# Two stacked LoRA residual layers folded into one fp32r hi/lo-split matrix, hand-synchronised across five engines in raw Bass

A Trainium2 kernel in raw Bass, reviewed for correctness before it was run.

## The reference

~~~python
import numpy as np
import jax
import jax.numpy as jnp
def _softmax(x, axis=-1):
    return jax.nn.softmax(x, axis=axis)
def _gelu(x):
    return jax.nn.gelu(x, approximate=True)
def _silu(x):
    return jax.nn.silu(x)
def _sigmoid(x):
    return jax.nn.sigmoid(x)
def _layernorm(x, axis=-1, eps=1e-05):
    m = jnp.mean(x, axis=axis, keepdims=True)
    v = jnp.var(x, axis=axis, keepdims=True)
    return (x - m) / jnp.sqrt(v + eps)
def _scatter_add(tgt, idx, src, axis=0):
    return tgt.at[idx].add(src)
def _segment_sum(src, seg, n):
    return jax.ops.segment_sum(src, seg, n)
kernel_name = 'mk_cond_resid_d2_seqx_r4_ffe75e'
def setup_inputs(seed: int=0):
    np.random.seed(seed)
    _w = jnp.asarray
    def _rec_inputs():
        import jax
        import jax.numpy as jnp
        _rk = jax.random.key(seed)
        x = -0.000125 + 0.9999 * jax.random.normal(jax.random.fold_in(_rk, 1), (8, 256, 1024), jnp.float32)
        _lenS = 256 - jax.random.randint(jax.random.fold_in(_rk, 7), (8,), 0, max(1, 256 // 4) + 1, jnp.int32)
        _lenS2 = 256 - jax.random.randint(jax.random.fold_in(_rk, 8), (8,), 0, max(1, 256 // 4) + 1, jnp.int32)
        itok_B_0_2 = jax.random.randint(jax.random.fold_in(_rk, 11), (8,), 0, 3, jnp.int32)
        itok_B_0_23 = jax.random.randint(jax.random.fold_in(_rk, 12), (8,), 0, 24, jnp.int32)
        return (x, itok_B_0_2, itok_B_0_23)
    x, itok_B_0_2, itok_B_0_23 = _rec_inputs()
    def _L0_cond_setup():
        import jax, jax.numpy as jnp
        import numpy as np
        B, S, D_IN, D_OUT = (4, 512, 1024, 1024)
        R, NUM_LABELERS = (32, 5)
        LORA_SCALING = 16 / 32
        key = jax.random.key(seed)
        k1, k2, k3, k4, k5 = jax.random.split(key, 5)
        x = jax.random.normal(k1, (B, S, D_IN), dtype=jnp.float32)
        labeler_index = jax.random.randint(k2, (B,), 0, NUM_LABELERS, dtype=jnp.int64)
        W = jax.random.normal(k3, (D_OUT, D_IN), dtype=jnp.float32) * 0.02
        lora_A = jax.random.normal(k4, (NUM_LABELERS, D_IN, R), dtype=jnp.float32) * 0.02
        lora_B_w = jax.random.normal(k5, (D_OUT, R), dtype=jnp.float32) * 0.02
        return {'x': x, 'labeler_index': labeler_index, 'W': W, 'lora_A': lora_A, 'lora_B_w': lora_B_w}
    _L0_cond_all = _L0_cond_setup()
    _L0_cond_in = {k: v for k, v in _L0_cond_all.items() if k in ('W', 'lora_A', 'lora_B_w')}
    del _L0_cond_all
    def _L1_cond_setup():
        import jax, jax.numpy as jnp
        import numpy as np
        R = 16
        ALPHA = 32
        SCALING = ALPHA / R
        SLOTS = 32
        IN_F = 1024
        OUT_F = 1024
        B, T = (8, 256)
        key = jax.random.key(seed)
        k1, k2, k3, k4, k5, k6 = jax.random.split(key, 6)
        x = jax.random.normal(k1, (B, T, IN_F), dtype=jnp.float32)
        adapter_mapping = jax.random.randint(k2, (B,), 0, SLOTS, dtype=jnp.int32)
        W = jax.random.normal(k3, (OUT_F, IN_F), dtype=jnp.float32) * 0.02
        b = jax.random.normal(k4, (OUT_F,), dtype=jnp.float32) * 0.02
        lora_As = jax.random.normal(k5, (SLOTS, IN_F, R), dtype=jnp.float32) * 0.02
        lora_Bs = jax.random.normal(k6, (SLOTS, R, OUT_F), dtype=jnp.float32) * 0.02
        return {'x': x, 'adapter_mapping': adapter_mapping, 'W': W, 'b': b, 'lora_As': lora_As, 'lora_Bs': lora_Bs}
    _L1_cond_all = _L1_cond_setup()
    _L1_cond_in = {k: v for k, v in _L1_cond_all.items() if k in ('W', 'b', 'lora_As', 'lora_Bs')}
    del _L1_cond_all
    return {'x': x, 'itok_B_0_2': itok_B_0_2, 'itok_B_0_23': itok_B_0_23, 'L0_cond_W': _L0_cond_in['W'], 'L0_cond_lora_A': _L0_cond_in['lora_A'], 'L0_cond_lora_B_w': _L0_cond_in['lora_B_w'], 'L1_cond_W': _L1_cond_in['W'], 'L1_cond_b': _L1_cond_in['b'], 'L1_cond_lora_As': _L1_cond_in['lora_As'], 'L1_cond_lora_Bs': _L1_cond_in['lora_Bs']}
def reference(x, itok_B_0_2, itok_B_0_23, L0_cond_W, L0_cond_lora_A, L0_cond_lora_B_w, L1_cond_W, L1_cond_b, L1_cond_lora_As, L1_cond_lora_Bs):
    import jax
    import jax.numpy as jnp
    def _L0_cond_ref(x, labeler_index, W, lora_A, lora_B_w):
        import jax, jax.numpy as jnp
        import numpy as np
        B, S, D_IN, D_OUT = (4, 512, 1024, 1024)
        R, NUM_LABELERS = (32, 5)
        LORA_SCALING = 16 / 32
        base = jnp.einsum('bsi,oi->bso', x, W)
        labelers_A = lora_A[labeler_index]
        low = jnp.einsum('bsi,bir->bsr', x, labelers_A)
        delta = jnp.einsum('bsr,or->bso', low, lora_B_w) * LORA_SCALING
        return base + delta
    def _L1_cond_ref(x, adapter_mapping, W, b, lora_As, lora_Bs):
        import jax, jax.numpy as jnp
        import numpy as np
        R = 16
        ALPHA = 32
        SCALING = ALPHA / R
        SLOTS = 32
        IN_F = 1024
        OUT_F = 1024
        B, T = (8, 256)
        base_out = jnp.einsum('bti,oi->bto', x, W) + b
        A = lora_As[adapter_mapping]
        Bm = lora_Bs[adapter_mapping]
        lora_h = jnp.einsum('bti,bir->btr', x, A)
        lora_out = jnp.einsum('btr,bro->bto', lora_h, Bm)
        return base_out + lora_out * SCALING
    x = x + _L0_cond_ref(x, itok_B_0_2, L0_cond_W, L0_cond_lora_A, L0_cond_lora_B_w)
    x = x + _L1_cond_ref(x, itok_B_0_23, L1_cond_W, L1_cond_b, L1_cond_lora_As, L1_cond_lora_Bs)
    return x
_drawn_inputs = setup_inputs
def setup_inputs(seed=0):
    import zlib
    import numpy as np
    out = dict(_drawn_inputs(seed))
    spreads = {}
    factors = {'L1_cond_b': 5.047}
    for name, (base, spread) in spreads.items():
        noise = np.random.default_rng([zlib.crc32(name.encode()), seed]).standard_normal(out[name].shape)
        drawn = base * np.exp(spread * noise) if base else spread * noise
        out[name] = jnp.asarray(drawn.astype(out[name].dtype))
    for name, factor in factors.items():
        out[name] = (out[name] * factor).astype(out[name].dtype)
    return out
~~~

## The kernel

A first version; none has passed the check yet.

The kernel folds (I+W0ᵀ)(I+W1ᵀ) once into a 1024×1024 matrix and reduces both adapters and the bias to 48 extra columns and one small right-hand matrix per batch. Every fp32 operand is split into a float32r high part and a remainder, so that three fp32r passes give nearly fp32 accuracy. The weight load and fold phase shares SBUF and PSUM with the per-token phase through overlays. Beside the DMA semaphores, one counting semaphore per compute engine, indexed by named program positions, orders everything.

~~~python
from contextlib import ExitStack
import concourse.bass as bass
from concourse import mybir
ACT = mybir.ActivationFunctionType
ALU = mybir.AluOpType
BF16 = mybir.dt.bfloat16
F32 = mybir.dt.float32
F32R = mybir.dt.float32r
I32 = mybir.dt.int32
B, T, D, RA, RB, NL, NS = 8, 256, 1024, 32, 16, 5, 32
S0, S1 = 0.5, 2.0
K = D // 128
NT = B * 2
U = RA + RB
CH = 280
MBW = 512 + 2 * U
RW = 2 * D + U
NWARM = 8
class Order:
    def __init__(self, names):
        self.names = list(names)
        self.at = {n: i + 1 for i, n in enumerate(self.names)}
        assert len(self.at) == len(self.names)
def split_pieces(m):
    return [(0, 256), (256, 512), (512, 1024)] if m == 0 else [(0, 1024)]
def early_loads():
    out = []
    for m in range(K):
        out.append(("C0", m, 0))
        for p in range(len(split_pieces(m))):
            out.append(("A", m, p))
        if m == 2:
            out.append(("B0", 0, 0))
        if m == 4:
            out.append(("A1", 0, 0))
        if m >= 4:
            out.append(("C1", 2 * (m - 4), 0))
            out.append(("C1", 2 * (m - 4) + 1, 0))
    out.append(("B1", 0, 0))
    return out
def lora_kernel(nc, xT, w0, w1T, la, lb, las, lbs, bias, i0, i1, out):
    LOADS = early_loads()
    pe_names = (
        [("P1", i) for i in range(K)] + [("GT", c) for c in range(3)] + [("BP", c) for c in range(2)]
        + [("TR", j) for j in range(2)] + [("TB", g, c) for g in range(2) for c in range(2)]
        + [("P2s", m) for m in range(K - 1)] + [("P2", i) for i in range(K)]
    )
    for t in range(NT):
        pe_names += [("U", t), ("UT", t), ("Z1", t), ("Z2", t)]
    pe_at = Order(pe_names).at
    act_prog, dve_prog = [], []
    for kind, m, p in LOADS:
        if kind == "A":
            lo, hi = split_pieces(m)[p]
            if lo <= 128 * m < hi:
                dve_prog.append(("I", kind, m))
        if (kind == "C0" and m < 4) or (kind == "C1" and m >= 4):
            dve_prog.append(("I", kind, m))
        act_prog.append(("H", kind, m, p))
        if kind == "B0":
            act_prog.append(("ZB",))
        dve_prog.append(("L", kind, m, p))
        if kind == "B0":
            dve_prog.append(("LB",))
    for i in range(K):
        act_prog.append(("MH", 0, i))
        dve_prog.append(("ML", 0, i))
    dve_prog += [("TM",)]
    act_prog += [("TMH",), ("GTS", 0), ("GTS", 1)]
    dve_prog += [("TML",), ("GTS", 2)]
    for c in range(2):
        act_prog.append(("BT", c))
        dve_prog.append(("BR", c))
    act_prog += [("BQ", 1), ("BQ", 2), ("BQ", 3)]
    for j in range(2):
        act_prog.append(("GH", j))
        dve_prog.append(("GL", j))
    for g in range(2):
        for c in range(2):
            dve_prog.append(("RG", g, c))
    for g in range(2):
        act_prog.append(("RH", g))
        dve_prog.append(("RL", g))
    act_prog.append(("bH",))
    dve_prog.append(("bL",))
    for h in range(2):
        act_prog.append(("xH", 0, h))
        dve_prog.append(("xL", 0, h))
    def slots(b):
        act_prog.extend([("aH", b), ("gH", b)])
        dve_prog.extend([("aL", b), ("gL", b)])
    slots(0)
    slots(1)
    for i in range(K):
        act_prog.append(("MH", 1, i))
        dve_prog.append(("ML", 1, i))
    for t in range(NT):
        b, h = divmod(t, 2)
        act_prog += [("UH", t), ("ST", t)]
        dve_prog += [("UL", t)]
        if b + 1 < B:
            act_prog.append(("xH", b + 1, h))
            dve_prog.append(("xL", b + 1, h))
            if h == 0 and b >= 1:
                slots(b + 1)
        dve_prog += [("zU", t), ("zO", t)]
        act_prog += [("zF", t)]
        if t == NT - 1:
            dve_prog.append(("zG", t))
    act_at, dve_at = Order(act_prog).at, Order(dve_prog).at
    P2BANK = [3, 4, 1, 2, 5, 6, 7, 0]
    SETS = [(3, 4, 1), (2, 5, 6)]
    TBANK = [7, 0]
    ctx = ExitStack()
    with ctx:
        sem = lambda n: ctx.enter_context(nc.semaphore(n))
        base = -(-nc.sbuf_base // 64) * 64
        arena = ctx.enter_context(nc.sbuf_tensor("arena", [128, (nc.sbuf_usable_end - base) // 4 - 16], F32))
        used = [0]
        def at(name, shape, dt, offset):
            return nc.alloc_sbuf_tensor_at(name, [128] + shape, dt, offset=base + offset)
        def region(size):
            o = used[0]
            used[0] += size
            return o
        ABLK, CBLK = 2144 * 4, 4096
        oA = region(K * ABLK)
        oC1 = region(K * CBLK)
        oCM = region(2 * K * MBW * 4)
        oMA = region(2 * K * 512 * 4)
        oRG = region(16384)
        oB1 = region(8192)
        oGHL = region(8192)
        oS = region(3072)
        oID = region(512)
        oMK = region(64)
        oUS = region(1024)
        assert base + used[0] <= nc.sbuf_usable_end
        A = at("A", [K, 2144], F32R, oA)
        C1 = at("C1", [K, 2, 512], F32R, oC1)
        C0 = at("C0", [K, 2, 512], F32R, oCM)
        MB = at("MB", [2, K, MBW], F32R, oCM)
        gts = at("gts", [D], F32, oCM + 32768)
        ZB = at("ZB", [K, 64], F32R, oCM + 32768 + 4096)
        Rg = at("Rg", [2, D], F32, oCM)
        Brep = at("Brep", [D], F32, oCM + 8192)
        Bt = at("Bt", [D], F32, oCM + 12288)
        braw = at("braw", [D], F32, oCM + 16384)
        bHL = at("bHL", [2, D], F32R, oCM + 20480)
        MA = at("MA", [2, K, 512], F32R, oMA)
        rawA = [at(f"rawA{i}", [D], F32, oMA + 4096 * i) for i in range(4)]
        rawC = [at(f"rawC{i}", [512], F32, oMA + 16384 + 2048 * i) for i in range(4)]
        rawB0 = at("rawB0", [K, RA], F32, oMA + 24576)
        rawA1 = at("rawA1", [B, K, RB], F32, oMA + 25600)
        RG = at("RG", [2, 2, D], F32R, oRG)
        A1 = at("A1", [2, K, B * RB], F32R, oRG)
        rawB1 = at("rawB1", [D], F32, oRG + 8192)
        B1 = at("B1", [2, D], F32R, oB1)
        G = at("G", [2, K, B * RB], F32R, oGHL)
        warm = at("warm", [512], BF16, oGHL)
        Tm = at("Tm", [B, RA], F32, oS)
        THL = at("THL", [2, B, RA], F32R, oS + 1024)
        rawA0 = [at(f"rawA0{i}", [K, RA], F32, oS + 1024 * i) for i in range(2)]
        ST = [at(f"ST{i}", [128], F32R, oS + 2048 + 512 * i) for i in range(2)]
        ident = at("ident", [128], F32, oID)
        mask = at("mask", [B], F32, oMK)
        US = [at(f"US{i}", [128], F32R, oUS + 512 * i) for i in range(2)]
        XHL = [at(f"XHL{i}", [2, K, T], F32R, oA + ABLK * 3 * i) for i in range(2)]
        xraw = [at(f"xraw{i}", [K, T], F32, oA + ABLK * (3 * i + 2)) for i in range(2)]
        zo = [at(f"zo{i}", [D], F32, oA + ABLK * 6 + 4096 * i) for i in range(4)]
        R = [at(f"R{i}", [RW], F32R, oC1 + CBLK * 3 * i) for i in range(2)]
        bank = [ctx.enter_context(nc.psum_tensor(f"bank{i}", [128, 512], F32)) for i in range(8)]
        s_pe, s_act, s_dve = sem("s_pe"), sem("s_act"), sem("s_dve")
        s_pool = sem("s_pool")
        d_A = [sem(f"d_A{i}") for i in range(4)]
        d_A0p = [sem(f"d_A0p{i}") for i in range(3)]
        d_C = [sem(f"d_C{i}") for i in range(4)]
        d_B0, d_A1, d_B1, d_bias = sem("d_lb"), sem("d_las"), sem("d_lbs"), sem("d_bias")
        d_x = [sem(f"d_x{i}") for i in range(2)]
        d_a0 = [sem(f"d_a0{i}") for i in range(2)]
        d_R = [sem(f"d_R{i}") for i in range(2)]
        d_z = [sem(f"d_z{i}") for i in range(4)]
        pool_at = Order(["warm", "id0", "ident", "mk0", "mk1", "mask", "zb", "us0", "us1", "R0", "R1"]).at
        c_index = {}
        for kind, m, _ in LOADS:
            if kind in ("C0", "C1"):
                c_index[kind, m] = len(c_index)
        c_order = sorted(c_index, key=c_index.get)
        def last_a(m):
            return len(split_pieces(m)) - 1
        R_DMAS = {b: (80 if b < 2 else 64) for b in range(B)}
        def r_ready(b):
            return sum(R_DMAS[c] for c in range(b % 2, b + 1, 2))
        block = ctx.enter_context(nc.Block())
        @block.gpsimd
        def _(eng):
            eng.memset(warm[:, :], 0.0).then_inc(s_pool, 1)
            eng.memset(ident[:, :], 0.0).then_inc(s_pool, 1)
            eng.wait_ge(s_pool, pool_at["id0"])
            eng.affine_select(out=ident[:, :], in_=ident[:, :], compare_op=ALU.not_equal, fill=1.0, base=0,
                              pattern=[[-1, 128]], channel_multiplier=1).then_inc(s_pool, 1)
            eng.memset(mask[:, :], S0).then_inc(s_pool, 1)
            eng.wait_ge(s_pool, pool_at["mk0"])
            eng.affine_select(out=mask[:, :], in_=mask[:, :], compare_op=ALU.is_ge, fill=0.0, base=0,
                              pattern=[[-RB, B]], channel_multiplier=1).then_inc(s_pool, 1)
            eng.wait_ge(s_pool, pool_at["mk1"])
            eng.affine_select(out=mask[:, :], in_=mask[:, :], compare_op=ALU.is_ge, fill=0.0, base=RB - 1,
                              pattern=[[RB, B]], channel_multiplier=-1).then_inc(s_pool, 1)
            eng.memset(ZB[:, :, 0:RA].bitcast(F32), 0.0).then_inc(s_pool, 1)
            for i in range(2):
                eng.memset(US[i][:, 0:U].bitcast(F32), 0.0)
                eng.memset(US[i][:, U:U + 1].bitcast(F32), 1.0)
                eng.memset(US[i][:, U + 1:128].bitcast(F32), 0.0).then_inc(s_pool, 1)
            for i in range(2):
                eng.wait_ge(s_pe, pe_at["P2s", 3 * i + 2])
                eng.memset(R[i][:, :].bitcast(F32), 0.0).then_inc(s_pool, 1)
        @block.sync
        def _(eng):
            def load(kind, m, p):
                if kind == "A":
                    lo, hi = split_pieces(m)[p]
                    if m >= 4:
                        eng.wait_ge(s_dve, dve_at["L", "A", m - 4, last_a(m - 4)])
                    s = d_A0p[p] if m == 0 else d_A[m % 4]
                    eng.dma_start(rawA[m % 4][:, lo:hi], w0[128 * m:128 * (m + 1), lo:hi]).then_inc(s, 16)
                elif kind in ("C0", "C1"):
                    n = c_index[kind, m]
                    if n >= 4:
                        k0, m0 = c_order[n - 4]
                        eng.wait_ge(s_dve, dve_at["L", k0, m0, 0])
                    o = 512 * (kind == "C1")
                    eng.dma_start(rawC[n % 4][:, :], w1T[128 * m:128 * (m + 1), o:o + 512]).then_inc(d_C[n % 4], 16)
                elif kind == "B0":
                    eng.dma_start(rawB0[:, :, :], lb).then_inc(d_B0, 16)
                elif kind == "A1":
                    for b in range(B):
                        eng.dma_start(rawA1[:, b, :, :], las[bass.ds(ia1[b], 1), :, :, :].rearrange(
                            "o p k r -> p (o k) r")).then_inc(d_A1, 16)
                elif kind == "B1":
                    for b in range(B):
                        eng.dma_start(rawB1[RB * b:RB * (b + 1), :], lbs[bass.ds(ia1[b], 1), :, :].rearrange(
                            "o r n -> (o r) n")).then_inc(d_B1, 16)
            ia0, ia1 = [], []
            for n, (kind, m, p) in enumerate(LOADS):
                if kind == "A1":
                    for b in range(B):
                        ia1.append(eng.value_load(i1[0:1, b:b + 1], min_val=0, max_val=NS - 1))
                load(kind, m, p)
            for b in range(B):
                ia0.append(eng.value_load(i0[0:1, b:b + 1], min_val=0, max_val=NL - 1))
            def load_a0(b):
                if b >= 2:
                    eng.wait_ge(s_dve, dve_at["aL", b - 2])
                eng.dma_start(rawA0[b % 2][:, :, :], la[bass.ds(ia0[b], 1), :, :, :].rearrange(
                    "o p k r -> p (o k) r")).then_inc(d_a0[b % 2], 16)
            def load_x(b):
                if b >= 2:
                    eng.wait_ge(s_dve, dve_at["xL", b - 2, 1])
                eng.dma_start(xraw[b % 2][:, :, :], xT[b]).then_inc(d_x[b % 2], 16)
            def load_r(b):
                g, q = divmod(b, 4)
                s = d_R[b % 2]
                def move(o, i):
                    eng.dma_start(o.bitcast(F32), i.bitcast(F32)).then_inc(s, 16)
                if b < 2:
                    eng.wait_ge(s_pool, pool_at[f"R{b}"])
                    move(R[b % 2][48:49, 0:2 * D], bHL[0:1, :, :].rearrange("p a n -> p (a n)"))
                else:
                    eng.wait_ge(s_pe, pe_at["Z2", 2 * (b - 2) + 1])
                u = RG[32 * q:32 * q + 32, g, :, :]
                v = B1[RB * b:RB * (b + 1), :, :]
                move(R[b % 2][0:32, 0:2 * D], u.rearrange("p a n -> p (a n)"))
                move(R[b % 2][64:96, 0:D], u[:, 0, :])
                move(R[b % 2][32:48, 0:2 * D], v.rearrange("p a n -> p (a n)"))
                move(R[b % 2][96:112, 0:D], v[:, 0, :])
            def store(t):
                if t < NT - 1:
                    eng.wait_ge(s_act, act_at["zF", t])
                    eng.wait_ge(s_dve, dve_at["zO", t])
                    eng.dma_start(out[128 * t:128 * (t + 1), :], zo[t % 4][:, :]).then_inc(d_z[t % 4], 16)
                else:
                    eng.wait_ge(s_dve, dve_at["zO", t])
                    eng.dma_start(out[128 * t:128 * (t + 1), 512:D], zo[t % 4][:, 512:D]).then_inc(d_z[t % 4], 16)
                    eng.wait_ge(s_act, act_at["zF", t])
                    eng.wait_ge(s_dve, dve_at["zG", t])
                    eng.dma_start(out[128 * t:128 * (t + 1), 0:512], zo[t % 4][:, 0:512]).then_inc(d_z[t % 4], 16)
            eng.wait_ge(s_pe, pe_at["BP", 1])
            eng.dma_start(braw[0:1, :], bias).then_inc(d_bias, 16)
            eng.wait_ge(s_pe, pe_at["TB", 1, 1])
            load_a0(0)
            load_a0(1)
            eng.wait_ge(s_pe, pe_at["P2s", 2])
            load_x(0)
            eng.wait_ge(s_act, act_at["bH",])
            eng.wait_ge(s_dve, dve_at["bL",])
            load_r(0)
            eng.wait_ge(s_pe, pe_at["P2s", 5])
            load_x(1)
            load_r(1)
            for t in range(NT):
                b, h = divmod(t, 2)
                if t >= 1:
                    store(t - 1)
                if h == 0 and b >= 1 and b + 1 < B:
                    load_r(b + 1)
                if h == 0 and b + 2 < B:
                    load_a0(b + 2)
                    load_x(b + 2)
            store(NT - 1)
            for i in range(4):
                eng.wait_ge(d_z[i], 16 * (NT // 4 + (i == (NT - 1) % 4)))
        def parts(kind, m, p):
            if kind == "A":
                lo, hi = split_pieces(m)[p]
                s, v = (d_A0p[p], 16) if m == 0 else (d_A[m % 4], 16 * (m // 4 + (m % 4 != 0)))
                return rawA[m % 4][:, lo:hi], A[:, m, lo:hi], A[:, m, 1088 + lo:1088 + hi], s, v
            if kind in ("C0", "C1"):
                n = c_index[kind, m]
                c = C0 if kind == "C0" else C1
                return rawC[n % 4][:, :], c[:, m, 0, :], c[:, m, 1, :], d_C[n % 4], 16 * (n // 4 + 1)
            if kind == "B0":
                return rawB0[:, :, :], A[:, :, D:D + RA], A[:, :, D + RA:D + 2 * RA], d_B0, 16
            if kind == "A1":
                h, l = (A1[:, x, :, :].rearrange("p k (b r) -> p b k r", b=B) for x in range(2))
                return rawA1[:, :, :, :], h, l, d_A1, 16 * B
            return rawB1[:, :], B1[:, 0, :], B1[:, 1, :], d_B1, 16 * B
        def slot(b, x):
            o = 0 if b % 2 == 0 else U + 512
            return MB[:, x, :, o:o + RA], MB[:, x, :, o + RA:o + U]
        def u_cols(t):
            o = 0 if (t // 2) % 2 == 0 else CH - U
            return slice(o, o + U)
        def z_cols(t):
            if (t // 2) % 2 == 0:
                return slice(U, CH), slice(512, 744), slice(744, D)
            return slice(0, CH - U), slice(792, D), slice(512, 792)
        @block.scalar
        def _(eng):
            def copy(o, i, scale=1.0):
                return eng.activation(o, i, ACT.Copy, scale=scale)
            for op in act_prog:
                k = op[0]
                if k == "H":
                    _, kind, m, p = op
                    raw, h, _, s, v = parts(kind, m, p)
                    eng.wait_ge(s, v)
                    if ("I", kind, m) in dve_at:
                        lo, hi = split_pieces(m)[p] if kind == "A" else (0, 512)
                        if kind != "A" or lo <= 128 * m < hi:
                            eng.wait_ge(s_dve, dve_at["I", kind, m])
                    ins = copy(h, raw, S1 if kind == "B1" else 1.0)
                elif k == "ZB":
                    eng.wait_ge(s_pool, pool_at["zb"])
                    ins = copy(ZB[:, :, RA:2 * RA], rawB0[:, :, :])
                elif k == "MH":
                    _, c, i = op
                    if c == 0:
                        eng.wait_ge(s_pe, pe_at["P1", i])
                        if i == 0:
                            eng.wait_ge(s_dve, dve_at["L", *LOADS[-1]])
                        ins = copy(MA[:, 0, i, :], bank[i][:, :])
                    else:
                        eng.wait_ge(s_pe, pe_at["P2", i])
                        ins = copy(MB[:, 0, i, U:U + 512], bank[P2BANK[i]][:, :])
                elif k == "TMH":
                    eng.wait_ge(s_dve, dve_at["TM",])
                    ins = copy(THL[:, 0, :, :], Tm[:, :, :])
                elif k == "GTS":
                    c = op[1]
                    eng.wait_ge(s_pe, pe_at["GT", c])
                    ins = copy(gts[:, 352 * c:352 * (c + 1)], bank[c][:, 0:352])
                elif k == "BT":
                    c = op[1]
                    eng.wait_ge(s_pe, pe_at["BP", 1])
                    ins = copy(Bt[0:32, 512 * c:512 * (c + 1)], bank[3 + c][32:64, :], S0)
                elif k == "BQ":
                    q = op[1]
                    eng.wait_ge(s_dve, dve_at["BR", 1])
                    ins = copy(Brep[32 * q:32 * q + 32, :], Brep[0:32, :])
                elif k == "GH":
                    j = op[1]
                    eng.wait_ge(s_pe, pe_at["TR", j])
                    ins = copy(G[:, 0, 4 * j:4 * j + 4, :].rearrange("p k n -> p (k n)"), bank[1 + j][:, :])
                elif k == "RH":
                    g = op[1]
                    eng.wait_ge(s_dve, dve_at["RG", g, 1])
                    ins = copy(RG[:, g, 0, :], Rg[:, g, :])
                elif k == "bH":
                    eng.wait_ge(d_bias, 16)
                    ins = copy(bHL[0:1, 0, :], braw[0:1, :])
                elif k == "xH":
                    _, b, h = op
                    if h == 0:
                        eng.wait_ge(d_x[b % 2], 16 * (b // 2 + 1))
                    if b >= 2:
                        eng.wait_ge(s_pe, pe_at["Z2", 2 * (b - 2) + h])
                    elif b == 1:
                        eng.wait_ge(s_pe, pe_at["P2s", 4])
                    ins = copy(XHL[b % 2][:, 0, :, 128 * h:128 * (h + 1)], xraw[b % 2][:, :, 128 * h:128 * (h + 1)])
                elif k == "aH":
                    b = op[1]
                    eng.wait_ge(d_a0[b % 2], 16 * (b // 2 + 1))
                    if b >= 2:
                        eng.wait_ge(s_pe, pe_at["U", 2 * (b - 2) + 1])
                    else:
                        eng.wait_ge(d_R[0], r_ready(0))
                        eng.wait_ge(d_R[1], r_ready(1))
                        eng.wait_ge(s_dve, dve_at["RL", 1])
                    ins = copy(slot(b, 0)[0], rawA0[b % 2][:, :, :])
                elif k == "gH":
                    b = op[1]
                    ins = copy(slot(b, 0)[1], G[:, 0, :, RB * b:RB * (b + 1)].bitcast(F32))
                elif k == "UH":
                    t = op[1]
                    eng.wait_ge(s_pe, pe_at["U", t])
                    if t >= 2:
                        eng.wait_ge(s_pe, pe_at["UT", t - 2])
                    elif t == 0:
                        eng.wait_ge(s_pool, pool_at["us1"])
                    ins = copy(US[t % 2][:, 0:U], bank[SETS[t % 2][0]][:, u_cols(t)])
                elif k == "ST":
                    t = op[1]
                    eng.wait_ge(s_pe, pe_at["UT", t])
                    if t >= 2:
                        eng.wait_ge(s_pe, pe_at["Z2", t - 2])
                    ins = copy(ST[t % 2][:, :], bank[TBANK[t % 2]][:, 0:128])
                elif k == "zF":
                    t = op[1]
                    eng.wait_ge(s_pe, pe_at["Z2", t])
                    if t >= 4:
                        eng.wait_ge(d_z[t % 4], 16 * (t // 4))
                    w = 256 if t == NT - 1 else 512
                    ins = copy(zo[t % 4][:, 0:w], bank[SETS[t % 2][2]][:, 0:w])
                ins.then_inc(s_act, 1)
        @block.vector
        def _(eng):
            def rest(o, i, h):
                return eng.tensor_tensor(o, i, h.bitcast(F32), ALU.subtract)
            eye = ident[:, :]
            for op in dve_prog:
                k = op[0]
                if k == "I":
                    _, kind, m = op
                    p = 0
                    if kind == "A":
                        p = [n for n, (lo, hi) in enumerate(split_pieces(m)) if lo <= 128 * m < hi][0]
                    raw, _, _, s, v = parts(kind, m, p)
                    o = (128 * m - (split_pieces(m)[p][0] if kind == "A" else 0)) % (D if kind == "A" else 512)
                    eng.wait_ge(s, v)
                    eng.wait_ge(s_pool, pool_at["ident"])
                    ins = eng.tensor_tensor(raw[:, o:o + 128], raw[:, o:o + 128], eye, ALU.add)
                elif k == "L":
                    _, kind, m, p = op
                    raw, h, l, s, v = parts(kind, m, p)
                    eng.wait_ge(s_act, act_at["H", kind, m, p])
                    if kind == "B1":
                        ins = eng.scalar_tensor_tensor(out=l, in0=raw, scalar=S1, in1=h.bitcast(F32),
                                                       op0=ALU.mult, op1=ALU.subtract)
                    else:
                        ins = rest(l, raw, h)
                elif k == "LB":
                    ins = rest(A[:, :, 1088 + D:1088 + D + RA], rawB0[:, :, :], A[:, :, D:D + RA])
                elif k == "ML":
                    _, c, i = op
                    eng.wait_ge(s_act, act_at["MH", c, i])
                    if c == 0:
                        ins = rest(MA[:, 1, i, :], bank[i][:, :], MA[:, 0, i, :])
                    else:
                        ins = rest(MB[:, 1, i, U:U + 512], bank[P2BANK[i]][:, :], MB[:, 0, i, U:U + 512])
                elif k == "TM":
                    eng.wait_ge(s_pe, pe_at["GT", 2])
                    eng.wait_ge(s_pool, pool_at["mask"])
                    ins = eng.tensor_tensor(Tm[:, :, :], bank[2][:, 320:352].unsqueeze(1).to_broadcast([128, B, RA]),
                                            mask[:, :].unsqueeze(2).to_broadcast([128, B, RA]), ALU.mult)
                elif k == "TML":
                    eng.wait_ge(s_act, act_at["TMH",])
                    ins = rest(THL[:, 1, :, :], Tm[:, :, :], THL[:, 0, :, :])
                elif k == "GTS":
                    ins = eng.tensor_copy(gts[:, 704:D], bank[2][:, 0:320])
                elif k == "BR":
                    c = op[1]
                    eng.wait_ge(s_act, act_at["BT", c])
                    ins = eng.scalar_tensor_tensor(out=Brep[0:32, 512 * c:512 * (c + 1)], in0=bank[3 + c][0:32, :],
                                                   scalar=S0, in1=Bt[0:32, 512 * c:512 * (c + 1)],
                                                   op0=ALU.mult, op1=ALU.add)
                elif k == "GL":
                    j = op[1]
                    eng.wait_ge(s_act, act_at["GH", j])
                    v = [G[:, x, 4 * j:4 * j + 4, :].rearrange("p k n -> p (k n)") for x in range(2)]
                    ins = rest(v[1], bank[1 + j][:, :], v[0])
                elif k == "RG":
                    _, g, c = op
                    eng.wait_ge(s_pe, pe_at["TB", g, c])
                    eng.wait_ge(s_act, act_at["BQ", 3])
                    ins = eng.tensor_tensor(Rg[:, g, 512 * c:512 * (c + 1)], bank[(5 + 2 * g + c) % 8][:, :],
                                            Brep[:, 512 * c:512 * (c + 1)], ALU.add)
                elif k == "RL":
                    g = op[1]
                    eng.wait_ge(s_act, act_at["RH", g])
                    ins = rest(RG[:, g, 1, :], Rg[:, g, :], RG[:, g, 0, :])
                elif k == "bL":
                    eng.wait_ge(s_act, act_at["bH",])
                    ins = rest(bHL[0:1, 1, :], braw[0:1, :], bHL[0:1, 0, :])
                elif k == "xL":
                    _, b, h = op
                    eng.wait_ge(s_act, act_at["xH", b, h])
                    c = slice(128 * h, 128 * (h + 1))
                    ins = rest(XHL[b % 2][:, 1, :, c], xraw[b % 2][:, :, c], XHL[b % 2][:, 0, :, c])
                elif k == "aL":
                    b = op[1]
                    eng.wait_ge(s_act, act_at["aH", b])
                    ins = rest(slot(b, 1)[0], rawA0[b % 2][:, :, :], slot(b, 0)[0])
                elif k == "gL":
                    b = op[1]
                    ins = eng.tensor_copy(slot(b, 1)[1], G[:, 1, :, RB * b:RB * (b + 1)].bitcast(F32))
                elif k == "UL":
                    t = op[1]
                    eng.wait_ge(s_act, act_at["UH", t])
                    ins = rest(US[t % 2][:, 64:64 + U], bank[SETS[t % 2][0]][:, u_cols(t)], US[t % 2][:, 0:U])
                elif k in ("zU", "zO"):
                    t = op[1]
                    eng.wait_ge(s_pe, pe_at["Z1", t])
                    if t >= 4:
                        eng.wait_ge(d_z[t % 4], 16 * (t // 4))
                    src, du, do = z_cols(t)
                    if k == "zU":
                        ins = eng.tensor_copy(zo[t % 4][:, du], bank[SETS[t % 2][0]][:, src])
                    else:
                        ins = eng.tensor_copy(zo[t % 4][:, do], bank[SETS[t % 2][1]][:, 0:CH])
                elif k == "zG":
                    t = op[1]
                    eng.wait_ge(s_act, act_at["zF", t])
                    ins = eng.tensor_copy(zo[t % 4][:, 256:512], bank[SETS[t % 2][2]][:, 256:512])
                ins.then_inc(s_dve, 1)
        @block.tensor
        def _(eng):
            mm = eng.matmul
            signals = []
            def done(ins, *name):
                signals.append(name)
                ins.then_inc(s_pe, 1)
            eng.wait_ge(s_pool, pool_at["warm"])
            for _ in range(NWARM):
                mm(bank[7][:, :], warm[:, 0:128], warm[:, :], start=True, stop=True)
            AH = lambda m, lo, hi: A[:, m, lo:hi]
            AL = lambda m, lo, hi: A[:, m, 1088 + lo:1088 + hi]
            for m in range(K):
                eng.wait_ge(s_act, act_at["H", "C0", m, 0])
                for i in range(K):
                    c = slice(128 * i, 128 * (i + 1))
                    p = [n for n, (lo, hi) in enumerate(split_pieces(m)) if lo <= 128 * i < hi][0]
                    first = 128 * i == split_pieces(m)[p][0]
                    if first:
                        eng.wait_ge(s_act, act_at["H", "A", m, p])
                    mm(bank[i][:, :], AH(m, c.start, c.stop), C0[:, m, 0, :], start=(m == 0), stop=False)
                    if i == 0:
                        eng.wait_ge(s_dve, dve_at["L", "C0", m, 0])
                    mm(bank[i][:, :], AH(m, c.start, c.stop), C0[:, m, 1, :], start=False, stop=False)
                    if first:
                        eng.wait_ge(s_dve, dve_at["L", "A", m, p])
                    ins = mm(bank[i][:, :], AL(m, c.start, c.stop), C0[:, m, 0, :], start=False, stop=(m == K - 1))
                    if m == K - 1:
                        done(ins, "P1", i)
            eng.wait_ge(s_act, act_at["H", "A1", 0, 0])
            eng.wait_ge(s_dve, dve_at["L", "A1", 0, 0])
            eng.wait_ge(s_dve, dve_at["LB",])
            for c in range(3):
                o = 352 * c
                eng.wait_ge(s_dve, dve_at["ML", 0, c])
                for n, (x, a) in enumerate(((0, AL), (1, AH), (0, AH))):
                    for m in range(K):
                        ins = mm(bank[c][:, 0:352], A1[:, x, m, :], a(m, o, o + 352),
                                 start=(n == 0 and m == 0), stop=(n == 2 and m == K - 1))
                done(ins, "GT", c)
            eng.wait_ge(s_act, act_at["ZB",])
            for c in range(2):
                C = (C0, C1)[c]
                eng.wait_ge(s_dve, dve_at["ML", 0, 3 + c])
                if c == 1:
                    eng.wait_ge(s_dve, dve_at["L", "C1", K - 1, 0])
                for m in range(K):
                    mm(bank[3 + c][0:64, :], A[:, m, D:D + 64], C[:, m, 0, :], start=(m == 0), stop=False)
                    ins = mm(bank[3 + c][0:64, :], ZB[:, m, :], C[:, m, 1, :], start=False, stop=(m == K - 1))
                done(ins, "BP", c)
            eng.wait_ge(s_act, act_at["GTS", 1])
            eng.wait_ge(s_dve, dve_at["GTS", 2])
            for j in range(2):
                for n in range(4):
                    i = 4 * j + n
                    ins = eng.transpose(bank[1 + j][:, 128 * n:128 * (n + 1)], gts[:, 128 * i:128 * (i + 1)], ident[:, :])
                done(ins, "TR", j)
            eng.wait_ge(s_dve, dve_at["TML",])
            eng.wait_ge(s_dve, dve_at["L", "B1", 0, 0])
            eng.wait_ge(s_dve, dve_at["ML", 0, K - 1])
            for g in range(2):
                for c in range(2):
                    bk = bank[(5 + 2 * g + c) % 8]
                    for n, (x, y) in enumerate(((0, 1), (1, 0), (0, 0))):
                        ins = mm(bk[:, :], THL[:, x, 4 * g:4 * g + 4, :].rearrange("p b r -> p (b r)"),
                                 B1[:, y, 512 * c:512 * (c + 1)], start=(n == 0), stop=(n == 2))
                    done(ins, "TB", g, c)
            free = {3: ("BR", 0), 4: ("BR", 1), 1: ("GL", 0), 2: ("GL", 1),
                    5: ("RG", 0, 0), 6: ("RG", 0, 1), 7: ("RG", 1, 0), 0: ("RG", 1, 1)}
            for m in range(K):
                for i in range(K):
                    bk = bank[P2BANK[i]]
                    if m == 0:
                        eng.wait_ge(s_dve, dve_at[free[P2BANK[i]]])
                    c = (128 * i, 128 * (i + 1))
                    mm(bk[:, :], AH(m, *c), C1[:, m, 0, :], start=(m == 0), stop=False)
                    mm(bk[:, :], AH(m, *c), C1[:, m, 1, :], start=False, stop=False)
                    ins = mm(bk[:, :], AL(m, *c), C1[:, m, 0, :], start=False, stop=(m == K - 1))
                    if m == K - 1:
                        done(ins, "P2", i)
                if m < K - 1:
                    done(ins, "P2s", m)
            for t in range(NT):
                b, h = divmod(t, 2)
                even = b % 2 == 0
                bU, bO, bF = (bank[n] for n in SETS[t % 2])
                x = lambda p, k: XHL[b % 2][:, p, k, 128 * h:128 * (h + 1)]
                r = R[b % 2]
                def passes(bk, M, o, w, order, lead=None, before=()):
                    for n, (px, pm) in enumerate(((1, 0), (0, 1), (0, 0))):
                        if n in dict(before):
                            dict(before)[n]()
                        for k in order:
                            if lead is not None:
                                lead(n, k)
                            ins = mm(bk[:, 0:w], x(px, k), M[:, pm, k, o:o + w],
                                     start=(n == 0 and k == order[0]), stop=False, skip_group_check=True)
                    return ins
                def delta(bk, o, w, stop=True):
                    mm(bk[:, 0:w], ST[t % 2][:, :], r[:, D + o:D + o + w], start=False, stop=False,
                       skip_group_check=True)
                    return mm(bk[:, 0:w], ST[t % 2][:, :], r[:, o:o + w], start=False, stop=True,
                              skip_group_check=True)
                def m_ready(n, k):
                    if t == 0 and n == 0:
                        eng.wait_ge(s_act, act_at["MH", 1, k])
                    if t == 0 and n == 1:
                        eng.wait_ge(s_dve, dve_at["ML", 1, k])
                eng.wait_ge(s_dve, dve_at["xL", b, h])
                if h == 0:
                    eng.wait_ge(s_dve, dve_at["gL", b])
                    eng.wait_ge(s_act, act_at["gH", b])
                if t >= 2:
                    eng.wait_ge(s_dve, dve_at["zU", t - 2])
                elif t == 1:
                    eng.wait_ge(s_dve, dve_at["ML", 1, P2BANK.index(SETS[1][0])])
                ins = passes(bU, MB, 0 if even else MBW - CH, CH, range(K), lead=m_ready)
                done(ins, "U", t)
                if t >= 2:
                    eng.wait_ge(s_dve, dve_at["zO", t - 2])
                elif t == 1:
                    eng.wait_ge(s_dve, dve_at["ML", 1, P2BANK.index(SETS[1][1])])
                def turn():
                    eng.wait_ge(s_dve, dve_at["UL", t])
                    if t >= 2:
                        eng.wait_ge(s_act, act_at["ST", t - 2])
                    else:
                        eng.wait_ge(s_dve, dve_at["ML", 1, P2BANK.index(TBANK[t])])
                    ins = eng.transpose(bank[TBANK[t % 2]][:, 0:128], US[t % 2][:, :].bitcast(F32), ident[:, :])
                    done(ins, "UT", t)
                passes(bO, MB, CH if even else U, CH, range(K), before=((2, turn),))
                if t >= 2:
                    eng.wait_ge(s_act, act_at["zF", t - 2])
                elif t == 1:
                    eng.wait_ge(s_dve, dve_at["ML", 1, P2BANK.index(SETS[1][2])])
                def early():
                    eng.wait_ge(s_act, act_at["ST", t])
                    eng.wait_ge(d_R[b % 2], r_ready(b))
                    delta(bU, 464 if even else 792, CH)
                    done(delta(bO, 744 if even else 512, CH), "Z1", t)
                passes(bF, MA, 0, 512, [4, 5, 6, 7, 0, 1, 2, 3], before=((1, early),))
                done(delta(bF, 0, 512), "Z2", t)
            assert signals == [tuple(n) for n in pe_names]
_INS = ["xT", "w0", "w1T", "la", "lb", "las", "lbs", "bias", "i0", "i1"]
def kernel(**inputs):
    import numpy as np
    import concourse.bacc as bacc
    from concourse.bass_utils import run_bass_kernel_spmd
    g = {n: np.asarray(v) for n, v in inputs.items()}
    c = np.ascontiguousarray
    arrays = {
        "xT": c(g["x"].reshape(B, T, K, 128).transpose(0, 3, 2, 1)),
        "w0": c(g["L0_cond_W"]),
        "w1T": c(g["L1_cond_W"].T),
        "la": c(g["L0_cond_lora_A"].reshape(NL, K, 128, RA).transpose(0, 2, 1, 3)),
        "lb": c(g["L0_cond_lora_B_w"].reshape(K, 128, RA).transpose(1, 0, 2)),
        "las": c(g["L1_cond_lora_As"].reshape(NS, K, 128, RB).transpose(0, 2, 1, 3)),
        "lbs": c(g["L1_cond_lora_Bs"]),
        "bias": c(g["L1_cond_b"].reshape(1, D)),
        "i0": c(g["itok_B_0_2"].reshape(1, B)),
        "i1": c(g["itok_B_0_23"].reshape(1, B)),
    }
    nc = bacc.Bacc("TRN2", target_bir_lowering=False, num_devices=1)
    args = [nc.dram_tensor(n, arrays[n].shape, mybir.dt.from_np(arrays[n].dtype), kind="ExternalInput").ap()
            for n in _INS]
    out = nc.dram_tensor("out", (B * T, D), F32, kind="ExternalOutput").ap()
    lora_kernel(nc, *args, out)
    r = run_bass_kernel_spmd(nc, [arrays], core_ids=[0])
    return r.results[0]["out"].reshape(B, T, D)
~~~

## The check

The check is the build for the chip, then a run in the instruction-level simulator with its race detector on. The run must end, and the outputs must be finite and agree with the reference within bounds. The ways it can end:

A. it passes
B. a data race: two accesses to the same memory (SBUF, PSUM or DRAM) that nothing orders, a PSUM bank conflict among them
C. a semaphore race: a wait that different increments can meet, or an increment or clear that is not ordered with a wait and can change what the wait sees
D. deadlock or hang: instructions wait on each other for ever, whether the build finds the cycle, the simulator stops, or the run times out
E. NaN or inf turns up in an output or on the way
F. wrong values: finite, but they differ from the reference by more than the check allows
G. a read of memory that was never written or still holds another tile's data, or an access out of bounds
H. the build refuses the kernel: no space, an operand or instruction that the hardware rules do not allow, or a check of the builder such as low-precision accumulation
I. the chip stops the program with an error

## The review, before the run

**Algebra and layout.** P1 and P2 give M[i,n] = Σₒ(I+W0)[o,i](I+W1ᵀ)[o,n]. `GT` gives ((I+W0ᵀ)A1)ᵀ, with Bwᵀ·A1 in columns 1024..1055. `BP` splits the hi and lo products over rows 0..31 and 32..63, and BT/BR add them. `ST` rows 0..47, 48 and 64..111 match the rows of `R`. The even split (232 columns plus 280) and the odd split agree with `z_cols`. The widest slice of `R` ends at 1816+280 = 2096 = RW. Spill from `delta` into the U columns comes after UH and UL.

**SBUF overlays.** The regions total 210,496 bytes, which should fit below the limit and is asserted.
- XHL, xraw and zo over A are covered by P2s 2, P2s 5, P2s 4 and Z1.
- `R` over C1 is covered by P2s 2 and P2s 5.
- MB over C0, Rg, Brep, braw and bHL is covered by `aH`, which waits for both `d_R` totals (80 and 80) and for RL 1.
- MA over the raw buffers is covered by `dve_at["L", *LOADS[-1]]`.
- THL, Tm, rawA0 and ST are covered by TB 1 1 and UT.

**Counts.**
- `d_A` gives 16 for m=4 and 32 for m=5, because m=0 has its own semaphores.
- `d_A1` and `d_B1` are waited on only at 128.
- `r_ready` is 80, 144 and so on, and the next group is issued only after Z2.
- `d_z[3]` ends at 80, as the final wait asks.
- Pool has 11 names and 11 increments. The PE order matches its assert.

**Deadlock.** Loads wait only on loads four slots earlier. In the token loop, sync, ACT, DVE and PE wait only on earlier work. No cycle was found over t=0..15.

**Uninitialised reads.** `R`, `US`, ZB's left half and gts (704+320) are fully written before use.

**PSUM, fold phase.** GT waits for `ML 0 c`, BP for `ML 0 3+c`, TR for the GTS copies, and TB for `ML 0 7`. P2 waits for each bank's last DVE reader through `free`. ACT and DVE never share a bank unordered, because each DVE reader of a shared bank waits for the ACT one.

**PSUM, entry to the token loop.** This place deserves the least trust. P2 leaves the second half of M in banks `P2BANK = [3, 4, 1, 2, 5, 6, 7, 0]`. Each bank is read twice: by ACT (`MH 1 i`), then by DVE (`ML 1 i`), which computes `bank[P2BANK[i]] - MB hi`. Tile t=0 uses `SETS[0] = (3, 4, 1)`, so bU is bank 3, which is P2BANK[0].

The guard on bU is `if t >= 2: ... zU` and `elif t == 1: ... ML`. For t=0 there is no bank wait. The only other waits before the first matmul are:
- xL(0,0), gL 0 and gH 0, all earlier in their programs than ML 1 0;
- `m_ready(0, 0)`, which waits for `act_at["MH", 1, 0]`.

`ML 1 0` on DVE is released by that same `MH 1 0`. PE's `start=True` write to bank 3 columns 0..279 and DVE's read of bank 3 columns 0..511 are therefore unordered. The DVE waits `ML 1 k` come only at n=1, after eight matmuls have written bank 3. They do cover bO (bank 4), bF (bank 1) and the transpose bank. MH 1 1..7 do not depend on ML, so no transitive path exists.

Timing probably hides it. PE still has P2 1..7 to finish (about 21 matmuls of 512 columns), and ML 1 0 likely ends first, so the values may be right. A detector that follows semaphore order still sees a PE write and a DVE read of one bank with nothing between them. The Trainium skill's PSUM page says such accesses to one bank and quadrant are not arbitrated and must be guarded by semaphore.

**Build.** No instruction takes two PSUM tensor inputs. Partition moves start on quadrants. DMAs bitcast both sides to F32, so they do not cast. Small doubt remains over `value_load` from DRAM and over fp32r operands filled as F32.

A 10%, B 79%, C 1%, D 2%, E 1%, F 2%, G 1%, H 4%, I 0%

Forecast: B

## The result

The version failed with a data race.

~~~text
PsumBankConflict: PSUM bank conflict (core 0): PE WRITE(bank3) and the earlier DVE READ(bank3) both use PSUM bank 3, partitions 0-31, and nothing orders them: the earlier instruction is DVE instruction #75 and engine PE is only synchronized with DVE instructions through #72. Two engines may not access one 2048-byte PSUM bank within the same 32-partition quadrant at the same time, reads included and whether or not their bytes overlap (here partitions 0-127 on DVE and 0-127 on PE): the bank is one single-ported RAM per partition and the hardware does not arbitrate. On trn2 the NEFF runs to completion and NRT reports TRAINIUM_NC_ERROR_TYPE_PSUM_COLLISION (NRT_EXEC_COMPLETED_WITH_ERR, code 1004), a colliding read can return corrupted data and a colliding Activation or DVE write is mostly dropped; measured for every pairing of a PE write, an Activation read or write and a DVE read or write in one block, clean across quadrants and across banks. Order the two with a semaphore wait, or put them on different banks. (neuron-cc's scheduler fences such pairs, in a pass concourse does not run; Tile serializes the accesses to each PSUM bank.)
Prior Instruction I-1098 : DVE TensorTensor wait:S[s_act]>=58 out=[dt.float32r@MB_52_set+4912:[[9728, 128], [1, 512]]] in=[dt.float32@bank3_set:[[512, 128], [1, 512]], dt.float32@MB_52_set+48:[[9728, 128], [1, 512]]] op=AluOpType.subtract  update:S[s_dve]++1
Current Instruction I-1863 :  PE Matmult wait:S[s_act]>=58 out=[dt.float32@bank3_set:[[512, 128], [1, 280]]] in=[dt.float32r@MB_52_set:[[9728, 128], [1, 280]], dt.float32r@XHL0_87_set+2048:[[4096, 128], [1, 128]]] start_tensor_calc=True stop_tensor_calc=False tile_size=(128, 128) tile_position=(0, 0) 
~~~

## The repair

A later version passed the same check. Against the failing version:

~~~diff
--- before.py
+++ after.py
@@ -646,14 +646,14 @@
                     eng.wait_ge(s_act, act_at["gH", b])
                 if t >= 2:
                     eng.wait_ge(s_dve, dve_at["zU", t - 2])
-                elif t == 1:
-                    eng.wait_ge(s_dve, dve_at["ML", 1, P2BANK.index(SETS[1][0])])
+                else:
+                    eng.wait_ge(s_dve, dve_at["ML", 1, P2BANK.index(SETS[t][0])])
                 ins = passes(bU, MB, 0 if even else MBW - CH, CH, range(K), lead=m_ready)
                 done(ins, "U", t)
                 if t >= 2:
                     eng.wait_ge(s_dve, dve_at["zO", t - 2])
-                elif t == 1:
-                    eng.wait_ge(s_dve, dve_at["ML", 1, P2BANK.index(SETS[1][1])])
+                else:
+                    eng.wait_ge(s_dve, dve_at["ML", 1, P2BANK.index(SETS[t][1])])
                 def turn():
                     eng.wait_ge(s_dve, dve_at["UL", t])
                     if t >= 2:
@@ -665,8 +665,8 @@
                 passes(bO, MB, CH if even else U, CH, range(K), before=((2, turn),))
                 if t >= 2:
                     eng.wait_ge(s_act, act_at["zF", t - 2])
-                elif t == 1:
-                    eng.wait_ge(s_dve, dve_at["ML", 1, P2BANK.index(SETS[1][2])])
+                else:
+                    eng.wait_ge(s_dve, dve_at["ML", 1, P2BANK.index(SETS[t][2])])
                 def early():
                     eng.wait_ge(s_act, act_at["ST", t])
                     eng.wait_ge(d_R[b % 2], r_ready(b))
~~~

## Which parts matter

Each of these was run through the same check:

- only the part of the repair at lines 649 to 650 (from `elif t == 1:`) of the failing version: passed the check
- only the part of the repair at lines 655 to 656 (from `elif t == 1:`) of the failing version: failed with a data race, as before
- only the part of the repair at lines 668 to 669 (from `elif t == 1:`) of the failing version: failed with a data race, as before

## Why

**The two accesses.** The message names a PE matmul writing bank 3 and a DVE subtract reading bank 3. Both can be identified from the printed offsets.

- The DVE output is `MB_52_set+4912`. One half of `MB` is 8·608 = 4864 words, and U = 48, so this is `MB[:, 1, 0, U:U+512]`. The instruction is `("ML", 1, 0)`, which reads columns 0..511 of `bank[P2BANK[0]]`, that is bank 3.
- The PE instruction reads `XHL0_87_set+2048` (low half of x, k = 0), writes 280 columns of bank 3 and has `start_tensor_calc=True`. With its wait on 58 it is the first matmul of `passes(bU, MB, ...)` at t = 0, since `SETS[0]` is `(3, 4, 1)`.

**The numbers.** Counting `act_prog` gives 57 entries up to the end of `slots(1)`, so `("MH", 1, 0)` is number 58. Both printed instructions wait for `S[s_act]>=58`. The same ACT increment therefore releases the DVE read and the PE write, and it orders neither against the other.

Counting `dve_prog` gives `("gL", 0)` number 72, `("gL", 1)` number 74 and `("ML", 1, 0)` number 75. The highest DVE value PE has waited for is `eng.wait_ge(s_dve, dve_at["gL", b])` at b = 0. That is the message's "through #72" against "#75".

**The missing wait.** The guard before bU reads `if t >= 2:` with `zU`, then `elif t == 1:` with `ML`. At t = 0 neither branch runs. `m_ready` does wait for `dve_at["ML", 1, k]`, but only when n == 1. By then the eight matmuls of n == 0 have been issued into bank 3. In n == 0 it waits only for `act_at["MH", 1, k]`. `MH 1 1` to `MH 1 7` wait on PE's `P2`, not on any `ML`, so no indirect path to `ML 1 0` exists.

**What the repair does.** The first edit turns `elif t == 1:` into `else:` and indexes `SETS[t][0]`. At t = 0 this becomes a wait for `dve_at["ML", 1, 0]`, that is s_dve >= 75, ahead of the first write to bank 3. At t = 1 the wait is unchanged. The run with only lines 649 to 650 repaired passed, so this edit is sufficient.

It is a cure and not a silencing: PE now waits for the completion of the instruction that reads the bank. It cannot form a cycle: `ML 1 0` waits on `MH 1 0`, which waits on `P2 0`, and what stands ahead of them in the ACT and DVE programs, the wait of `aH` on the `d_R` loads included, needs nothing later on PE than `P2s 5`. PE issues all of these before the token loop.

**The other two edits.** The edits at lines 655 to 656 and 668 to 669 guard bO (bank 4) and bF (bank 1) at t = 0. Each alone still failed as before, since bU stayed open. They are also redundant at t = 0. The bU passes precede bO and bF in PE's program, and their n == 1 trip has already waited for `ML 1 0` through `ML 1 7`. The passing run without them agrees.

**What is not settled.** The report shows missing order, not an overlap in time. No run shows whether the two accesses would actually coincide, or whether the output values were wrong.

## On a chip

Yes, if the two coincide: the Trainium skill's PSUM page says a PE write and a VectorE read of one bank and quadrant raise `PSUM_COLLISION` (the run completes with status 1004) and that colliding reads mostly get wrong data. By the code the bytes also overlap (columns 0..279), so a matmul landing first would make `ML 1 0` subtract from a U partial sum instead of M. Whether the timing on a chip makes them meet is not shown.

## The review in hindsight

The review found the exact pair and chose the right letter. The deciding step compared the bank guard over t = 0, 1 and 2, then followed `m_ready` by n: "`ML 1 0` on DVE is released by that same `MH 1 0`." It also predicted that the bO and bF guards were already covered, which the runs of parts bear out.

One step is weak: "Timing probably hides it." It counts the 21 matmuls left after `P2 0` as slack for `ML 1 0`. But `MH 1 0` stands behind `aH 0` in `act_prog`, and `aH 0` waits for `eng.wait_ge(d_R[1], r_ready(1))`. Those DMAs start only after `P2s 5` and the memset of `R[1]`. If ACT arrives after PE has finished `P2 7`, one increment of `s_act` releases both instructions at once, and the slack is gone. The forecast did not rest on this step.

## What to carry to other kernels

Where a PSUM bank passes from one phase to the next, list every engine that still reads it and check that the first writer waits for each of them, on the very first trip as well as the later ones. When two engines read the same bank in turn, a wait on the first reader does not cover the second, which may be released by that same increment. A wait placed inside an accumulation pass protects only the writes after it. The Trainium skill's PSUM page asks for semaphore guards by bank and quadrant, not by address.
